# A change to a kernel

A Trainium2 kernel in raw Bass. Each change is traced through the code before it is run; then its result is given, and at the end why.

## The inputs

From the reference program:

~~~python
kernel_name = 'mk_gnn_preln_d4_gnn_r32_8bf77c'
~~~

The reference program's inputs, by name, type and shape:

~~~text
x: float32 [3125, 64]
src: int32 [103125]
dst: int32 [103125]
edge_type_4: int32 [103125]
edge_type_8: int32 [103125]
L0_gnn_W1: float32 [64, 64]
L0_gnn_b1: float32 [64]
L0_gnn_gamma1: float32 [64]
L0_gnn_beta1: float32 [64]
L0_gnn_W2: float32 [64, 64]
L0_gnn_b2: float32 [64]
L1_gnn_W1: float32 [4, 64, 64]
L1_gnn_root1: float32 [64, 64]
L1_gnn_b1: float32 [64]
L1_gnn_W2: float32 [4, 64, 64]
L1_gnn_root2: float32 [64, 64]
L1_gnn_b2: float32 [64]
L2_gnn_rule_ids: int32 [4]
L2_gnn_W_r: float32 [8, 64, 64]
L2_gnn_Wq_w: float32 [64, 64]
L2_gnn_Wq_bias: float32 [64]
L2_gnn_Wk_w: float32 [192, 64]
L2_gnn_Wk_bias: float32 [64]
L2_gnn_rule_emb: float32 [32, 64]
L2_gnn_bias: float32 [64]
L2_gnn_ln_g: float32 [64]
L2_gnn_ln_b: float32 [64]
L3_gnn_W1: float32 [64, 128]
L3_gnn_b1: float32 [64]
L3_gnn_W2: float32 [64, 64]
L3_gnn_b2: float32 [64]
~~~

## The kernel

This version passes the check below. Parts that the changes do not touch are left out, as marked.

~~~python
from contextlib import ExitStack
import concourse.bass as bass
from concourse import mybir
F32 = mybir.dt.float32
BF16 = mybir.dt.bfloat16
I32 = mybir.dt.int32
ALU = mybir.AluOpType
ACT = mybir.ActivationFunctionType
AX = mybir.AxisListType
N = 3125
D = 64
NP = 125
NK = N // NP
E = 103125
BLK = 512
CPB = BLK // 128
BODY = 12
NBP = -(-E // BLK)
NBP += NBP % 2
TURNS, TAIL = divmod(NBP, BODY)
BPP = 8
PCS = -(-NBP // BPP)
NB = PCS * BPP
EP = NB * BLK
# ... lines 25 to 27 left out
NG = NB // GRP
GC = GRP * CPB
PL = EP // PCS
PQ = 4 * PCS
R4, R8 = 4, 8
RW = D + R8 + 4
ZROW = EP
BIG = 3.3e38
HEADS = EP // 128
HALF = NBP // 2
# ... lines 38 to 40 left out
def build(nc, A, out, dbg=None):
    with ExitStack() as ctx:
# ... lines 43 to 48 left out
        hold_d = dram("hold_d", [EP], BF16)
        cap_d = dram("cap_d", [EP], BF16)
        ends_d = dram("ends_d", [N + 1], F32)
        idx4_d = dram("idx4_d", [NG, 128, GC], I32)
        idx8_d = dram("idx8_d", [NG, 128, GC], I32)
        scan_d = dram("scan_d", [EP + 1, D])
# ... lines 55 to 57 left out
        spread_d = dram("spread_d", [EP + N, RW])
        msg_d = dram("msg_d", [EP, D])
        score_d = dram("score_d", [4, EP])
        PA = sb("PA", [128, 4096])
        PB = sb("PB", [128, 4096])
        PC = sb("PC", [128, 6400])
        same_prev = sb("same_prev", [PQ, PL], BF16)
        same_next = sb("same_next", [PQ, PL], BF16)
        last_of_run = sb("last_of_run", [PQ, PL], BF16)
# ... lines 67 to 78 left out
        fold = sb("fold", [PQ, PCS])
        srow = sb("srow", [1, 4, PQ + 1])
        scol = sb("scol", [PQ, 4])
        G = sb("G", [128, RING, CPB, D + RW])
        GS = sb("GS", [128, 2, CPB, 2 * D])
        EX = sb("EX", [128, 3, CPB, RW])
        idx = sb("idx", [128, 3, GC], I32)
        scal = sb("scal", [128, NB * CPB])
        G2 = G[:, :, :, :].rearrange("p r c w -> p (r c w)")[:, 0:4 * CPB * 2 * D].rearrange(
            "p (s h c f) -> p s h c f", s=4, c=CPB, h=2)
        GS2 = GS[:, :, :, :].rearrange("p s c (h f) -> p s c h f", h=2)
        hold = sb("hold", [128, FLAGS, BLK], BF16)
        cap = sb("cap", [D, FLAGS, BLK], BF16)
        held = sb("held", [RW, 2, BLK])
        prod = sb("prod", [RW, 2, BLK])
        act_sb = sb("act_sb", [D, 2, BLK])
        run = sb("run", [128, 2, BLK])
        O = sb("O", [128, 4, 2, CPB, D])
# ... lines 97 to 127 left out
        with nc.Block() as block:
# ... lines 129 to 147 left out
                sp.wait_ge(loaded, n_loads[0])
            @block.gpsimd
            def _(g):
                L = pool_line
                L.step(g, g.iota(PA[:, 0:128].bitcast(I32), [[1, 128]], base=0, channel_multiplier=0))
                L.step(g, g.iota(PA[:, 128:129].bitcast(I32), [[0, 1]], base=0, channel_multiplier=1))
                L.step(g, g.iota(PA[0:NP, 256:256 + NK].bitcast(I32), [[1, NK]], base=0, channel_multiplier=NK))
                g.sem_inc(iot, 1)
            @block.vector
            def _(v):
                L = dve_line
                v.wait_ge(iot, 1)
                L.step(v, v.tensor_copy(PB[:, 0:129], PA[:, 0:129].bitcast(I32)))
                L.step(v, v.tensor_scalar(ident[:, :], PB[:, 0:128], PB[:, 128:129], None, ALU.is_equal))
                L.step(v, v.tensor_copy(P_(iota8), PB[:, 0:R8]))
                L.step(v, v.memset(P_(ones), 1.0))
                L.step(v, v.tensor_copy(fold[:, :], ident[0:PQ, 0:PCS]))
                for t in range(1, 4):
                    L.step(v, v.tensor_tensor(fold[:, :], fold[:, :], ident[0:PQ, t * PCS:(t + 1) * PCS], ALU.add))
                L.step(v, v.memset(G[:, :, :, 2 * D + R8:], 1.0))
                L.step(v, v.memset(run[:, :, :], 0.0))
                L.step(v, v.memset(held[:, :, :], 0.0))
        with nc.Block() as block:
            @block.vector
            def _(v):
                L = dve_line
                L.step(v, v.memset(w4[0:D, :], 1.0))
                L.step(v, v.tensor_copy(w4[D:RW, :], ident[D:RW, D + R8:RW]))
                L.step(v, v.tensor_reduce(small[D:RW, 1, 0:1], ident[D:RW, D:D + R8], AX.X, ALU.add))
                L.step(v, v.tensor_tensor(w4[D:RW, :], w4[D:RW, :],
                                          small[D:RW, 1, 0:1].to_broadcast([RW - D, 4]), ALU.add))
# ... lines 179 to 185 stand in the diff
                dx = A["dst_ext"]
                sp.dma_start(cur, dx[1:EP + 1].rearrange("(p f) -> p f", p=128)).then_inc(edge_in, 16)
                sp.dma_start(prv, dx[0:EP].rearrange("(p f) -> p f", p=128)).then_inc(edge_in, 16)
                sp.wait_ge(flags_up, 1)
                sp.dma_start(hold_d.rearrange("(p f) -> p f", p=128), PB[:, 0:HEADS // 2].bitcast(BF16)).then_inc(flags_out, 16)
                sp.dma_start(cap_d.rearrange("(p f) -> p f", p=128), PB[:, HEADS // 2:HEADS].bitcast(BF16)).then_inc(flags_out, 16)
                sp.wait_ge(flags_out, 32)
            @block.vector
            def _(v):
                L = dve_line
                v.wait_ge(edge_in, 32)
                hf = PB[:, HEADS:2 * HEADS]
                L.step(v, v.tensor_tensor(hf, cur, prv, ALU.is_equal))
                L.step(v, v.tensor_copy(PB[:, 0:HEADS // 2].bitcast(BF16), hf))
                L.step(v, v.tensor_scalar(hf, hf, 0.5, 2.0, ALU.subtract, ALU.mult))
                L.step(v, v.tensor_scalar(PB[:, HEADS // 2:HEADS].bitcast(BF16), hf, BIG, None, ALU.mult))
                v.sem_inc(flags_up, 1)
                L.step(v, v.memset(zeros, 0.0))
        carry_req = sem("carry_req"); carry_row = sem("carry_row"); carry_back = sem("carry_back"); carry_col = sem("carry_col")
        carries = [0]
        def scan_pieces(v, dst, flag, flag_min, val, op0, op1, rest, back):
            L = dve_line
            w = slice(None, None, -1) if back else slice(None)
            far = 0 if back else PL - 1
            L.step(v, v.tensor_tensor_scan(dst[:, w], flag[:, w], val[:, w], rest, op0, op1))
            L.step(v, v.tensor_copy(scol[:, 0:1], dst[:, far:far + 1]))
            L.step(v, v.tensor_copy(scol[:, 1:2], flag_min))
            c = carries[0] = carries[0] + 1
            v.sem_inc(carry_req, 1)
            v.wait_ge(carry_row, c)
            L.step(v, v.tensor_copy(srow[:, 0, 0:PQ], ps[2][0:1, 0:PQ]))
# ... lines 217 to 236 left out
        FC = PL // 512
        TB = BPP * CPB // 2
        def fold_pe(pe, src, rowt, n):
            pe.wait_ge(kinds_up, n)
            for j in range(FC):
                if j >= 2:
                    pe.wait_ge(fold_out, (n - 1) * FC + j - 1)
                pe.matmul(ps[2 + j % 2][0:PCS, :], fold[:, :], src[:, 512 * j:512 * (j + 1)], start=True, stop=True
                          ).then_inc(folded, 1)
            pe.wait_ge(fold_out, n * FC)
            for j in range(2 * TB):
                b, c = divmod(j, CPB)
                last = pe.transpose(ps[4 + j // TB][:, (j % TB) * PCS:(j % TB + 1) * PCS],
                                    rowt[:, 512 * b + c:512 * (b + 1):CPB], ident[0:PCS, 0:PCS])
            last.then_inc(edge_major, 1)
        def fold_act(a, rowt, n):
            for j in range(FC):
                a.wait_ge(folded, (n - 1) * FC + j + 1)
                a.copy(rowt[:, 512 * j:512 * (j + 1)], ps[2 + j % 2][0:PCS, :]).then_inc(fold_out, 1)
        def edge_major_out(v, dst, n):
            v.wait_ge(edge_major, n)
            for h in range(2):
                dve_line.step(v, v.tensor_copy(dst.rearrange("p (i j) -> p j i", i=PCS)[:, TB * h:TB * h + TB, :],
                                               ps[4 + h][:, 0:TB * PCS].rearrange("p (j i) -> p j i", i=PCS)))
        srcs = PA[:, 0:HEADS].bitcast(I32)
        t4s = PA[:, HEADS:2 * HEADS].bitcast(I32)
        t8s = PA[:, 2 * HEADS:3 * HEADS].bitcast(I32)
        heads_i = PA[0:NP, 3 * HEADS:4 * HEADS].bitcast(I32)
        nid_i = PA[0:NP, 4 * HEADS:4 * HEADS + NK].bitcast(I32)
        em = lambda d: d.rearrange("g p c -> p g c")
        em3 = lambda t: t.rearrange("p (g c) -> p g c", c=GC)
        types_in = sem("types_in"); idx_up = sem("idx_up"); idx_out = sem("idx_out"); nid_up = sem("nid_up")
        rows_at = sem("rows_at"); rows_in = sem("rows_in"); ends_up = sem("ends_up"); ends_out = sem("ends_out")
        ends_in = sem("ends_in"); pieces_in = sem("pieces_in"); onehot_at = sem("onehot_at"); kinds_in = sem("kinds_in")
        zfill = sem("zfill")
        nid, cnt, rowc, end, start, tmp = (small[0:NP, j, 0:NK] for j in (0, 1, 2, 3, 4, 6))
        rowc_i = small[0:NP, 5, 0:NK].bitcast(I32)
        drows = PC[0:NP, 0:NK * 128].bitcast(I32).rearrange("p (k c) -> p k c", c=128)
        pa, pb, pc = (t[0:PQ, 0:PL] for t in (PA, PB, PC))
        def load_types(sp):
# ... lines 277 to 298 stand in the diff
        def count_rows(v):
            L = dve_line
            v.wait_ge(types_in, 64)
            for t in (t4s, t8s):
                L.step(v, v.tensor_scalar(PB[:, 0:HEADS], t, float(N), None, ALU.mult))
                L.step(v, v.tensor_tensor(t, PB[:, 0:HEADS], srcs, ALU.add))
            v.sem_inc(idx_up, 1)
            v.wait_ge(nid_up, 1)
            L.step(v, v.tensor_copy(nid, nid_i))
            heads = PB[0:NP, HEADS:2 * HEADS]
            L.step(v, v.tensor_copy(heads, heads_i))
            for k in range(NK):
                L.step(v, v.tensor_scalar(PB[0:NP, 0:HEADS], heads, nid[:, k:k + 1], 0.0, ALU.is_le, ALU.add,
                                          accum_out=cnt[:, k:k + 1]))
            L.step(v, v.tensor_scalar(rowc, cnt, -1.0, 0.0, ALU.add, ALU.max))
            L.step(v, v.tensor_copy(rowc_i, rowc))
            v.sem_inc(rows_at, 1)
        def store_indices(sp):
            sp.wait_ge(idx_up, 1)
            sp.dma_start(em(idx4_d), em3(t4s)).then_inc(idx_out, 16)
            sp.dma_start(em(idx8_d), em3(t8s)).then_inc(idx_out, 16)
        def gather_rows(g):
            g.wait_ge(rows_at, 1)
            for k in range(NK):
                g.indirect_dma_start(drows[:, k, :], None, A["dst_rows"],
                                     bass.IndirectOffsetOnAxis(ap=rowc_i[:, k:k + 1], axis=0)).then_inc(rows_in, 16)
        def find_ends(v):
            L = dve_line
            v.wait_ge(rows_in, 16 * NK)
            le = PB[0:NP, 0:NK * 128].rearrange("p (k c) -> p k c", c=128)
            L.step(v, v.tensor_tensor(le, drows, bcast(nid, 128), ALU.is_le))
            L.step(v, v.tensor_reduce(cnt, le, AX.X, ALU.add))
            L.step(v, v.scalar_tensor_tensor(end, rowc, 128.0, cnt, ALU.mult, ALU.add))
# ... lines 332 to 338 stand in the diff
            for t in range(4):
                q = slice(t * PCS, (t + 1) * PCS)
                for j, tile in ((1, PA), (0, PB), (2, PC)):
                    sp.dma_start(tile[q, 0:PL].bitcast(I32), dx[j:j + EP].rearrange("(i f) -> i f", i=PCS)
                                 ).then_inc(pieces_in, 16)
            sp.wait_ge(ends_out, 16)
            sp.dma_start(start, ends_d[0:N].rearrange("(p k) -> p k", p=NP)).then_inc(ends_in, 16)
        def index_runs(v):
            L = dve_line
            v.wait_ge(ends_in, 16)
            L.step(v, v.tensor_tensor(nonempty[:, :], end, start, ALU.is_gt))
            L.step(v, v.tensor_scalar(straddle[:, :], start, float(HALF * BLK), None, ALU.is_lt))
            L.step(v, v.tensor_scalar(tmp, end, float(HALF * BLK), None, ALU.is_gt))
            L.step(v, v.tensor_tensor(straddle[:, :], straddle[:, :], tmp, ALU.mult))
            L.step(v, v.tensor_scalar(tmp, end, -1.0 - ZROW, None, ALU.add))
            L.step(v, v.tensor_tensor(tmp, tmp, nonempty[:, :], ALU.mult))
            L.step(v, v.tensor_scalar(tmp, tmp, float(ZROW), None, ALU.add))
            L.step(v, v.tensor_copy(end_idx[:, :], tmp))
            L.step(v, v.tensor_scalar(tmp, nid, float(EP), None, ALU.add))
            L.step(v, v.tensor_tensor(start, start, tmp, ALU.subtract))
            L.step(v, v.tensor_tensor(start, start, nonempty[:, :], ALU.mult))
            L.step(v, v.tensor_tensor(start, start, tmp, ALU.add))
            L.step(v, v.tensor_copy(start_idx[:, :], start))
        def piece_flags(v):
            L = dve_line
            v.wait_ge(pieces_in, 16 * 12)
            L.step(v, v.tensor_tensor(same_prev[:, :], pa.bitcast(I32), pb.bitcast(I32), ALU.is_equal))
            v.sem_inc(onehot_at, 1)
            L.step(v, v.tensor_tensor(same_next[:, :], pa.bitcast(I32), pc.bitcast(I32), ALU.is_equal))
            L.step(v, v.tensor_scalar(last_of_run[:, :], same_next[:, :], -1.0, 1.0, ALU.mult, ALU.add))
            L.step(v, v.tensor_reduce(small[0:PQ, 6, 0:1], same_prev[:, :], AX.X, ALU.min))
            L.step(v, v.tensor_reduce(small[0:PQ, 6, 1:2], same_next[:, :], AX.X, ALU.min))
            L.step(v, v.tensor_scalar(small[0:PQ, 6, 3:4], small[0:PQ, 6, 0:1], 0.5, 2.0, ALU.subtract, ALU.mult))
            L.step(v, v.tensor_reduce(small[0:PQ, 7, 0:4], ident[0:PQ, 0:PQ].rearrange("q (t i) -> q t i", i=PCS),
                                      AX.X, ALU.add))
            L.step(v, v.tensor_tensor(small[0:PQ, 7, 4:8], small[0:PQ, 7, 0:4], iota8[0:PQ, 0:4], ALU.mult))
            L.step(v, v.tensor_reduce(small[0:PQ, 6, 2:3], small[0:PQ, 7, 4:8], AX.X, ALU.add))
        def load_kinds(sp):
            sp.wait_ge(onehot_at, 1)
            for t in range(4):
                q = slice(t * PCS, (t + 1) * PCS)
                sp.dma_start(PB[q, 0:PL].bitcast(I32), A["t4_nat"].rearrange("(i f) -> i f", i=PCS)).then_inc(kinds_in, 16)
        def count_kinds(v):
            v.wait_ge(kinds_in, 64)
            dve_line.step(v, v.tensor_scalar(pa, pb.bitcast(I32), small[0:PQ, 6, 2:3], None, ALU.is_equal))
            scan_pieces(v, pb, same_prev, small[0:PQ, 6, 0:1], pa, ALU.mult, ALU.add, 0.0, False)
        def spread_counts(v):
            L = dve_line
            L.step(v, v.tensor_tensor(pb, pb, last_of_run[:, :], ALU.mult))
            scan_pieces(v, pc, same_next, small[0:PQ, 6, 1:2], pb, ALU.mult, ALU.add, 0.0, True)
            L.step(v, v.tensor_tensor(pc, pc, pa, ALU.mult))
            v.sem_inc(kinds_up, 1)
        def norms(v):
            L = dve_line
            edge_major_out(v, PB[:, 0:HEADS], 1)
            L.step(v, v.tensor_scalar(PB[:, 0:HEADS], PB[:, 0:HEADS], 1.0, None, ALU.max))
# ... lines 395 to 401 stand in the diff
            "vector": {2: count_rows, 6: find_ends, 8: lambda v: (index_runs(v), piece_flags(v)), 10: count_kinds,
                       12: spread_counts, 15: norms},
        }
        def layer_norm(v, a, src, dst, sqrt_req, sqrt_done, n, tile, affine=None):
            L = dve_line
            m, s = small[0:NP, 0, 0:NK], small[0:NP, 1, 0:NK]
            L.step(v, v.tensor_reduce(m, src, AX.X, ALU.add))
            L.step(v, v.tensor_scalar(m, m, 1.0 / D, None, ALU.mult))
            L.step(v, v.tensor_tensor(dst, src, bcast(m, D), ALU.subtract))
            L.step(v, v.tensor_tensor(tile, dst, dst, ALU.mult))
            L.step(v, v.tensor_reduce(s, tile, AX.X, ALU.add))
            L.step(v, v.tensor_scalar(s, s, 1.0 / D, EPS, ALU.mult, ALU.add))
            v.sem_inc(sqrt_req, 1)
            v.wait_ge(sqrt_done, n)
            L.step(v, v.reciprocal(s, small[0:NP, 2, 0:NK]))
            L.step(v, v.tensor_tensor(dst, dst, bcast(s, D), ALU.mult))
        sqrt_req = sem("sqrt_req"); sqrt_done = sem("sqrt_done"); sqrts = [0]
        def sqrt_act(a, n, width=NP):
            a.wait_ge(sqrt_req, n)
            a.activation(small[0:NP, 2, 0:NK], small[0:NP, 1, 0:NK], ACT.Sqrt).then_inc(sqrt_done, 1)
        hT = PA[0:D, 0:N]
        zT = PB[0:D, 0:N]
        scratch = PC[0:NP, 0:NK * D].rearrange("p (k f) -> p k f", f=D)
        turn_in = sem("turn_in"); turn_pe = sem("turn_pe"); turn_act = sem("turn_act"); turns = [0]
        mm_pe = sem("mm_pe"); mm_out = sem("mm_out"); mms = [0]
        def turn_nodes(pe, src, t):
            pe.wait_ge(turn_in, t + 1)
            for g in range(7):
                if g >= 2:
                    pe.wait_ge(turn_act, 7 * t + g - 1)
                for k in range(4 * g, min(4 * g + 4, NK)):
# ... lines 433 to 440 left out
        def gather_ends(g):
            for k in range(NK):
                g.indirect_dma_start(gn[:, k, :], None, scan_d[:, :],
# ... lines 444 to 478 left out
        def all_blocks(eng, body, side=None):
# ... lines 480 to 482 left out
            cuts = sorted({1, TURNS, *side})
            for lo, hi in zip(cuts, cuts[1:]):
# ... lines 485 to 489 left out
            for u in range(TAIL):
                body(TURNS, u, TAIL - 1 - u)
        def first(i, u):
            return isinstance(i, int) and i * BODY + u == 0
        def sweep(kind, table, idx_dram, scale=False, side={}):
# ... lines 495 to 500 left out
            with nc.Block() as block:
                @block.sync
                def _(sp):
                    def body(i, u, left):
                        b = i * BODY + u
                        if u % GRP == 0:
                            s = gathered[(u - 2 * GRP - 1) % RING]
                            gated(sp, s, landed(s, i, u - 2 * GRP - 1, RING, 16 * CPB))
# ... lines 509 to 514 left out
                        if spread:
                            gated(sp, heldt, through(heldt, i, u - 2))
                            sp.dma_start(EX[:, u % 3, :, :], blk(spread_d[0:EP, :])[b]).then_inc(spread_in[u % 3], 16)
                    all_blocks(sp, body, side.get("sync"))
                    for j, s in enumerate(stored):
                        sp.wait_ge(s, sent[s.num] + 16 * len(range(j, NBP, 4)))
                    if kind == "score":
                        for j, s in enumerate(msg_out):
                            sp.wait_ge(s, sent[s.num] + 16 * len(range(j, NBP, RING)))
                @block.gpsimd
                def _(g):
                    def body(i, u, left):
# ... lines 527 to 531 left out
                        for c in range(CPB):
                            q = (u % GRP) * CPB + c
# ... lines 534 to 538 left out
                def _(pe):
                    def turn_spread(i, u):
# ... lines 541 to 543 left out
                        for c in range(CPB):
                            last = pe.transpose(ps[2 + u % 2][0:W, c:BLK:CPB], EX[:, u % 3, c, 0:W], ident[:, :])
                        last.then_inc(heldt, 1)
                    def turn_gathered(i, u):
# ... lines 548 to 551 left out
                        gated(pe, s, landed(s, i, u, RING, 16 * CPB))
                        src = GS[:, u % 2, :, 0:D] if scale else G[:, u % RING]
                        cc = slice(D, D + RW) if kind == "score" else slice(0, D)
                        for c in range(CPB):
                            last = pe.transpose(ps[u % 2][0:W, c:BLK:CPB], src[:, c, cc], ident[:, :])
                        last.then_inc(turned_, 1)
                    def turn_back(i, u):
                        wait_for(pe, scanned, through(scanned, i, u + 1))
                        gated(pe, copied, through(copied, i, u - 1))
                        for c in range(CPB):
                            last = pe.transpose(ps[6 + u % 2][:, c * D:(c + 1) * D], run[0:D, u % 2, c:BLK:CPB],
# ... lines 563 to 596 left out
                def _(v):
                    def spread_over(i, u):
# ... lines 599 to 603 left out
                        v.tensor_tensor_scan(held[0:W, u % 2, :], hold[0:W, u % FLAGS, :], ps[2 + u % 2][0:W, :],
                                             held[0:W, (u + 1) % 2, BLK - 1:BLK], ALU.mult, ALU.add).then_inc(held_up, 1)
                    def one_hot(i, u):
                        wait_for(v, turned_, through(turned_, i, u + 1 - RING))
                        v.tensor_tensor(G[:, u % RING, :, 2 * D:2 * D + R8], bcast(per_edge(i, u).bitcast(I32), R8),
                                        iota8[:, :].unsqueeze(1).to_broadcast([128, CPB, R8]),
                                        ALU.is_equal).then_inc(scaled, 1)
                    def scale_rows(i, u):
                        s = gathered[u % RING]
                        wait_for(v, s, landed(s, i, u, RING, 16 * CPB))
# ... lines 614 to 622 left out
                    def reduce_runs(i, u):
# ... lines 624 to 633 left out
                        v.tensor_tensor_scan(run[0:D, u % 2, :], flag, val, run[0:D, (u + 1) % 2, BLK - 1:BLK],
# ... lines 635 to 663 left out
                def _(a):
# ... lines 665 to 668 left out
                    def store_runs(i, u):
                        wait_for(a, backt, through(backt, i, u + 1))
                        wait_for(a, stored[u % 4], landed(stored[u % 4], i, u - 4, 4))
                        a.activation(O[:, u % 4, 0, :, :], ps[6 + u % 2][:, 0:CPB * D].rearrange("p (c f) -> p c f", c=CPB),
                                     ACT.Copy).then_inc(copied, 1)
                        gated(a, copied, through(copied, i, u + 1))
                        a.dma_start(blk(scan_d[0:EP, :])[i * BODY + u], O[:, u % 4, 0, :, :]).then_inc(stored[u % 4], 16)
                    def body(i, u, left):
                        b = i * BODY + u
                        if kind == "score":
                            gated(a, gathered[u], landed(gathered[u], i, u, RING, 16 * CPB))
# ... lines 680 to 685 left out
                            a.dma_start(score_d.rearrange("r (b e) -> b r e", e=BLK)[b], sc_sb[:, u % 4, :]
# ... lines 687 to 699 left out
            for s, on in ((turned_, True), (scaled, scale or kind == "score"), (scanned, kind != "score"),
                          (heldt, spread), (held_up, spread), (joined, spread), (relued, kind == "max"),
                          (mixed, spread), (backt, kind != "score"), (copied, True)):
                sent[s.num] += NBP * on
            for j, s in enumerate(idx_in):
                sent[s.num] += 16 * len(range(j, -(-NBP // GRP), 3))
            for slots, by in ((flag_in, n_flags), (spread_in, 16 * spread), (gathered, 16 * CPB), (stored, 16),
                              (msg_out, 16 * (kind == "score"))):
                for j, s in enumerate(slots):
                    sent[s.num] += by * len(range(j, NBP, len(slots)))
        def per_edge(i, u):
            return scal[:, bass.ds(i * (BODY * CPB) + u * CPB, CPB)]
        def sweep_messages():
            two_in = gathered_m
            hold2 = hold_d[0:NBP * BLK].rearrange("(h b e) -> b h e", h=2, e=BLK)
            msg2, scan2 = (d[0:NBP * BLK, :].rearrange("(h b p c) f -> b p h c f", h=2, p=128, c=CPB) for d in (msg_d, scan_d))
            with nc.Block() as block:
                @block.sync
                def _(sp):
                    def body(i, u, left):
                        b = i * BODY + u
                        gated(sp, scanned, through(scanned, i, u + 1 - FLAGS))
                        sp.dma_start(hold[:, u % FLAGS, :], hold2[b].unsqueeze(1).to_broadcast([2, D, BLK])
                                     ).then_inc(flag_in[u % FLAGS], 16)
                        gated(sp, scaled, through(scaled, i, u - 3))
                        sp.dma_start(G2[:, u % 4], msg2[b]).then_inc(two_in[u % 4], 16)
                    pair_blocks(sp, body)
                    for j, s in enumerate(stored):
                        sp.wait_ge(s, sent[s.num] + 16 * len(range(j, HALF, 4)))
                @block.tensor
                def _(pe):
                    def turn(i, u):
                        wait_for(pe, scaled, through(scaled, i, u + 1))
                        gated(pe, scanned, through(scanned, i, u - 1))
                        for c in range(CPB):
                            last = pe.transpose(ps[u % 2][:, c:BLK:CPB], GS2[:, u % 2, c, :, :].rearrange("p h f -> p (h f)"),
                                                ident[:, :])
                        last.then_inc(turned_, 1)
                    def body(i, u, left):
                        if left:
                            turn(i, u + 1)
                        wait_for(pe, scanned, through(scanned, i, u + 1))
                        gated(pe, copied, through(copied, i, u - 1))
                        for c in range(CPB):
                            last = pe.transpose(ps[6 + u % 2][:, c * 128:(c + 1) * 128], run[:, u % 2, c:BLK:CPB], ident[:, :])
                        last.then_inc(backt, 1)
                    turn(0, 0)
                    pair_blocks(pe, body)
                @block.vector
                def _(v):
                    L = dve_line
                    L.step(v, v.memset(run[:, :, :], 0.0))
                    def scale_rows(i, u):
# ... lines 753 to 755 left out
                        for h in range(2):
                            ins = v.tensor_tensor(GS2[:, u % 2, :, h, :], G2[:, u % 4, h, :, :],
                                                  bcast(scal[:, bass.ds(i * (BODY * CPB) + (u + h * HALF) * CPB, CPB)], D),
                                                  ALU.mult)
                        ins.then_inc(scaled, 1)
                    def body(i, u, left):
# ... lines 762 to 768 left out
                        v.tensor_tensor_scan(run[:, u % 2, :], hold[:, u % FLAGS, :], ps[u % 2][:, :],
                                             run[:, (u + 1) % 2, BLK - 1:BLK], ALU.mult, ALU.add).then_inc(scanned, 1)
# ... lines 771 to 773 left out
                def _(a):
                    def body(i, u, left):
                        b = i * BODY + u
                        wait_for(a, backt, through(backt, i, u + 1))
                        wait_for(a, stored[u % 4], landed(stored[u % 4], i, u - 4, 4))
                        a.activation(O[:, u % 4], ps[6 + u % 2][:, :].rearrange("p (c h f) -> p h c f", h=2, f=D), ACT.Copy
                                     ).then_inc(copied, 1)
                        gated(a, copied, through(copied, i, u + 1))
                        a.dma_start(scan2[b], O[:, u % 4]).then_inc(stored[u % 4], 16)
                    pair_blocks(a, body)
# ... lines 784 to 789 left out
        sent.update({s.num: 0 for s in gathered_m})
        def pair_blocks(eng, body):
            for u in range(BODY):
                body(0, u, BODY)
            with eng.Fori(1, HALF // BODY) as i:
                for u in range(BODY):
                    body(i, u, BODY)
            for u in range(HALF % BODY):
                body(HALF // BODY, u, HALF % BODY - 1 - u)
        def blk(d):
            return d.rearrange("(b p c) f -> b p c f", p=128, c=CPB)
        def seg_bcast(d, b, parts):
            return d.rearrange("(b e) -> b e", e=BLK)[b].unsqueeze(0).to_broadcast([parts, BLK])
        def norm_phase():
            sqrts[0] += 1
            n = sqrts[0]
            with nc.Block() as block:
                @block.vector
                def _(v):
                    layer_norm(v, None, xn[:, :, :], hn[:, :, :], sqrt_req, sqrt_done, n, scratch)
                    dve_line.step(v, v.tensor_scalar(hn[:, :, :], hn[:, :, :], 0.0, None, ALU.max))
                @block.scalar
                def _(a):
                    sqrt_act(a, n)
        def store_table(dst_d):
            with nc.Block() as block:
                @block.sync
                def _(sp):
                    sp_line.step(sp, sp.dma_start(node(dst_d), hn[:, :, :]), 16)
        norm_phase()
        store_table(tab_d)
# ... lines 821 to 826 stand in the diff
            @block.vector
            def _(v):
                L = dve_line
                v.wait_ge(ends_rows, 16 * NK)
                L.step(v, v.tensor_tensor(gn[:, :, :], gn[:, :, :], hn[:, :, :], ALU.add))
                v.sem_inc(turn_in, 1)
                for c, (a0, w) in enumerate(CHUNKS):
                    v.wait_ge(zcp, c + 1)
                    L.step(v, v.bn_stats(bn[:, c, :], zT[:, a0:a0 + w]))
                L.step(v, v.bn_aggr(bnm[:, :], bn[:, :, :]))
                L.step(v, v.tensor_scalar(bnc[:, 0:1], bnm[:, 1:2], EPS, None, ALU.add))
                v.sem_inc(bnr, 1)
                v.wait_ge(bnr, 2)
                L.step(v, v.reciprocal(bnc[:, 2:3], bnc[:, 1:2]))
                L.step(v, v.tensor_tensor(bnc[:, 2:3], bnc[:, 2:3], cols[:, 1:2], ALU.mult))
                L.step(v, v.tensor_tensor(bnc[:, 3:4], bnm[:, 0:1], bnc[:, 2:3], ALU.mult))
                L.step(v, v.tensor_tensor(bnc[:, 3:4], cols[:, 2:3], bnc[:, 3:4], ALU.subtract))
                v.sem_inc(bnr, 1)
            @block.tensor
            def _(pe):
                turn_nodes(pe, gn, 0)
                pe.wait_ge(turn_act, 7)
                for c, (a0, w) in enumerate(CHUNKS):
                    if c >= 2:
                        pe.wait_ge(zcp, c - 1)
                    pe.matmul(ps[2 + c % 2][0:D, 0:w], w0a[:, :], hT[:, a0:a0 + w], start=True, stop=True).then_inc(zup, 1)
                pe.wait_ge(h1b, 1)
                for k in range(NK):
                    if k and k % 8 == 0:
                        pe.wait_ge(h1c, (k // 8) - 1) if k >= 16 else None
                    last = pe.transpose(ps[4 + (k // 8) % 2][0:NP, (k % 8) * D:(k % 8 + 1) * D], zT[:, k * NP:(k + 1) * NP],
# ... lines 858 to 861 left out
            def _(a):
                turn_copy(a, 0)
                for c, (a0, w) in enumerate(CHUNKS):
                    a.wait_ge(zup, c + 1)
                    a.activation(zT[:, a0:a0 + w], ps[2 + c % 2][0:D, 0:w], ACT.Identity, bias=cols[:, 0:1]).then_inc(zcp, 1)
                a.wait_ge(bnr, 1)
                a.activation(bnc[:, 1:2], bnc[:, 0:1], ACT.Sqrt).then_inc(bnr, 1)
                a.wait_ge(bnr, 3)
                a.activation(zT, zT, ACT.Relu, bias=bnc[:, 3:4], scale=bnc[:, 2:3]).then_inc(h1b, 1)
                for gidx in range(4):
                    w = min(8, NK - 8 * gidx)
                    a.wait_ge(h1b, gidx + 2)
                    a.copy(hn[:, 8 * gidx:8 * gidx + w, :].rearrange("p k f -> p (k f)"), ps[4 + gidx % 2][0:NP, 0:w * D]).then_inc(h1c, 1)
# ... lines 875 to 891 left out
            def _(g):
                gather_ends(g)
            @block.vector
            def _(v):
                add_ends(v, hn[:, :, :])
                v.sem_inc(turn_in, 1)
                dve_line.step(v, v.tensor_tensor(xn[:, :, :], xn[:, :, :],
                                                 rows[:, 0, :].unsqueeze(1).to_broadcast([NP, NK, D]), ALU.add))
                for k in range(NK):
                    v.wait_ge(mm_pe, k + 1)
                    v.tensor_tensor(xn[:, k, :], xn[:, k, :], ps[2 + k % 2][0:NP, 0:D], ALU.add).then_inc(mm_out, 1)
                v.wait_ge(mm_out, NK)
            @block.tensor
            def _(pe):
                turn_nodes(pe, gn, 1)
                pe.wait_ge(turn_act, 14)
                node_matmul(pe, w0b[:, :], D)
            @block.scalar
            def _(a):
                turn_copy(a, 1)
# ... lines 912 to 916 left out
                def _(sp):
                    sp_line.step(sp, sp.dma_start(node(out), xn[:, :, :]), 16)
            return
        def conv_tables(w, b_row):
# ... lines 921 to 923 left out
            H4 = [PB[0:NP, :], PC[0:NP, :]]
# ... lines 925 to 927 left out
                def _(v):
                    v.sem_inc(turn_in, 1)
                    for k in range(NK):
                        v.wait_ge(mm_pe, base + k + 1)
                        p = ps[2 + k % 2]
                        for h in range(2):
                            o = H4[h][:, 0:2 * NK * D].rearrange("p (t k f) -> p t k f", t=2, f=D)[:, :, k, :]
                            v.tensor_copy(o, p[0:NP, 2 * h * D:2 * (h + 1) * D].rearrange("p (t f) -> p t f", t=2))
                        v.tensor_tensor(rn[:, k, :], p[0:NP, R4 * D:(R4 + 1) * D], rows[:, b_row, :], ALU.add).then_inc(mm_out, 1)
                    v.wait_ge(mm_out, base + NK)
                    v.sem_inc(tab_up, 1)
                @block.tensor
                def _(pe):
                    turn_nodes(pe, hn, t)
                    pe.wait_ge(turn_act, 7 * (t + 1))
                    node_matmul(pe, w[:, :, :].rearrange("d r e -> d (r e)"), (R4 + 1) * D)
                @block.scalar
                def _(a):
                    turn_copy(a, t)
                @block.sync
                def _(sp):
                    tabs[0] += 1
                    sp.wait_ge(tab_up, tabs[0])
                    for t_ in range(R4):
                        sp.dma_start(node(tab4_d[t_ * N:(t_ + 1) * N, :]), v4(t_)).then_inc(tab_out, 16)
                    sp.wait_ge(tab_out, 16 * R4 * tabs[0])
# ... lines 954 to 958 left out
                def _(g):
                    gather_ends(g)
                @block.vector
                def _(v):
                    add_ends(v, rn[:, :, :])
                    finish(v, dve_line)
# ... lines 965 to 975 left out
                def _(sp):
                    sp_line.step(sp, sp.dma_start(node(out), xn[:, :, :]), 16)
# ... lines 978 to 981 left out
            def _(g):
                g.indirect_dma_start(emb[:, :], None, A["L2_gnn_rule_emb"],
                                     bass.IndirectOffsetOnAxis(ap=rid[:, 0:1], axis=0)).then_inc(emb_in, 16)
                g.wait_ge(emb_in, 16)
# ... lines 986 to 1002 left out
            def _(pe):
                pe.wait_ge(emb_in, 16)
                pe.transpose(ps[0][0:D, 0:D], wk[:, 0, :], ident[0:D, 0:D])
                pe.transpose(ps[0][0:D, D:D + 4], emb[:, :], ident[0:4, 0:4])
                pe.transpose(ps[0][0:D, 2 * D:3 * D], w3[:, D:2 * D], ident[0:D, 0:D])
                pe.transpose(ps[0][0:D, 3 * D:4 * D], w3[:, 0:D], ident[0:D, 0:D])
                pe.transpose(ps[0][0:D, 4 * D:5 * D], w3b[:, :], ident[0:D, 0:D]).then_inc(w_tr, 1)
                pe.wait_ge(w_rel, 1)
                pe.wait_ge(w_cp, 1)
                pe.matmul(ps[1][0:D, 0:R8], wk[:, 1, :], relT[:, :], start=True, stop=True)
                pe.matmul(ps[1][0:D, R8:R8 + 4], wk[:, 2, :], embT[:, :], start=True, stop=True).then_inc(w_tr, 1)
# ... lines 1014 to 1017 left out
        rrows = PC[0:NP, 0:NK * RW].rearrange("p (k f) -> p k f", f=RW)
        T8 = PC[0:NP, NK * RW:NK * RW + 4 * R8 * 2 * D // 4 * 1]
        t8buf = [PC[0:NP, 2048 + 1024 * s:2048 + 1024 * (s + 1)].rearrange("p (t f) -> p t f", t=R8) for s in range(4)]
# ... lines 1021 to 1023 left out
        def scatter_rows(g, n):
            for k in range(NK):
                g.indirect_dma_start(spread_d, bass.IndirectOffsetOnAxis(ap=start_idx[:, k:k + 1], axis=0),
# ... lines 1027 to 1046 left out
            def _(pe):
                turn_nodes(pe, hn, t)
                pe.wait_ge(turn_act, 7 * (t + 1))
                for c, (a0, w) in enumerate(CHUNKS):
                    if c >= 2:
                        pe.wait_ge(q_cp, c - 1)
                    pe.matmul(ps[4 + c % 2][0:D, 0:w], wq[:, :], hT[:, a0:a0 + w], start=True, stop=True).then_inc(q_pe, 1)
                pe.wait_ge(q_cp, len(CHUNKS))
                node_matmul(pe, m2[:, :], RW, qT)
                mms[0] += NK
                pe.wait_ge(mm_out, mms[0])
                node_matmul(pe, w2r[:, :, :].rearrange("d r e -> d (r e)"), R8 * D)
                mms[0] += NK
            @block.scalar
            def _(a):
                turn_copy(a, t)
                for c, (a0, w) in enumerate(CHUNKS):
                    a.wait_ge(q_pe, c + 1)
                    a.activation(qT[:, a0:a0 + w], ps[4 + c % 2][0:D, 0:w], ACT.Identity, bias=cols[:, 3:4]).then_inc(q_cp, 1)
            @block.gpsimd
            def _(g):
                g.wait_ge(rr_up, 1)
                scatter_rows(g, 16 * NK)
            @block.sync
            def _(sp):
                sp_line.step(sp, sp.dma_start(em3(scal[:, :].bitcast(I32)), em(A["t8_it"])), 16)
                tv = tab8_d.rearrange("(t p k) f -> k p t f", t=R8, k=NK)
                for k in range(NK):
                    sp.wait_ge(mm_out, base + NK + k + 1)
                    sp.dma_start(tv[k], t8buf[k % 4]).then_inc(t8_out[k % 4], 16)
                for s in range(4):
                    sp.wait_ge(t8_out[s], 16 * len(range(s, NK, 4)))
        sweep("score", tab8_d, idx8_d)
        s_in = sem("s_in"); exp_req = sem("exp_req"); exp_done = sem("exp_done")
        with nc.Block() as block:
            a_, b_, c_ = (t_[0:PQ, 0:PL] for t_ in (PA, PB, PC))
            capp = c_[:, 0:PL // 2].bitcast(BF16)
            attrow = PB[0:PCS, 0:PL]
            @block.sync
            def _(sp):
                for r in range(4):
                    sp.dma_start(PA[r * PCS:(r + 1) * PCS, 0:PL], score_d[r].rearrange("(i f) -> i f", i=PCS)).then_inc(s_in, 16)
# ... lines 1089 to 1110 left out
            def _(pe):
                for j in range(4):
                    carry_pe(pe, 3 + j, j % 2 == 1)
                fold_pe(pe, pa, attrow, 2)
            @block.scalar
            def _(a):
                a.wait_ge(exp_req, 1)
                a.activation(a_, a_, ACT.Exp).then_inc(exp_done, 1)
                fold_act(a, attrow, 2)
# ... lines 1120 to 1125 left out
        with nc.Block() as block:
            @block.sync
            def _(sp):
                sp.dma_start(PC[0:NP, 1600:1600 + D], row_bcast(scan_d[HALF * BLK - 1, :], NP, D)).then_inc(seam_in, 16)
                sp.wait_ge(seam_in, 16)
            @block.gpsimd
            def _(g):
                gather_ends(g)
            @block.vector
            def _(v):
                L = dve_line
                add_ends(v, rb(3))
                v.wait_ge(seam_in, 16)
                seam = PC[0:NP, 1600:1600 + D]
                L.step(v, v.tensor_tensor(rn[:, :, :], seam.unsqueeze(1).to_broadcast([NP, NK, D]),
                                          bcast(straddle[:, :], D), ALU.mult))
                L.step(v, v.tensor_tensor(gn[:, :, :], gn[:, :, :], rn[:, :, :], ALU.add))
                layer_norm(v, None, gn[:, :, :], rn[:, :, :], sqrt_req, sqrt_done, n_sq, scratch)
                L.step(v, v.tensor_tensor(rn[:, :, :], rn[:, :, :], rb(4), ALU.mult))
                L.step(v, v.tensor_tensor(rn[:, :, :], rn[:, :, :], rb(5), ALU.add))
                L.step(v, v.tensor_scalar(rn[:, :, :], rn[:, :, :], 0.0, None, ALU.max))
                L.step(v, v.tensor_tensor(xn[:, :, :], xn[:, :, :], rn[:, :, :], ALU.add))
            @block.scalar
            def _(a):
                sqrt_act(a, n_sq)
# ... lines 1151 to 1154 left out
                def _(sp):
                    sp_line.step(sp, sp.dma_start(node(out), xn[:, :, :]), 16)
# ... lines 1157 to 1163 left out
            def _(v):
                L = dve_line
                v.sem_inc(turn_in, 1)
                L.step(v, v.memset(rrows[:, :, D:RW], 0.0))
                for k in range(NK):
                    v.wait_ge(mm_pe, base + k + 1)
                    v.tensor_copy(rn[:, k, :], ps[2 + k % 2][0:NP, 0:D])
                    v.tensor_tensor(rrows[:, k, 0:D], ps[2 + k % 2][0:NP, D:2 * D], rows[:, 6, :], ALU.add).then_inc(mm_out, 1)
                v.wait_ge(mm_out, base + NK)
                v.sem_inc(rr_up, 1)
            @block.tensor
            def _(pe):
                turn_nodes(pe, hn, t)
                pe.wait_ge(turn_act, 7 * (t + 1))
                node_matmul(pe, w3t[:, :, :].rearrange("d r e -> d (r e)"), 2 * D)
            @block.scalar
            def _(a):
                turn_copy(a, t)
            @block.gpsimd
            def _(g):
                g.wait_ge(rr_up, 2)
                scatter_rows(g, 32 * NK)
            @block.sync
            def _(sp):
                sp.wait_ge(rr_up, 2)
                sp.dma_start(node(tab_d), rn[:, :, :]).then_inc(s3_out, 16)
                sp.wait_ge(s3_out, 16)
# ... lines 1191 to 1194 left out
            def _(g):
                gather_ends(g)
            @block.vector
            def _(v):
                L = dve_line
                L.step(v, v.tensor_tensor(rn[:, :, :], rb(7), bcast(nonempty[:, :], D), ALU.mult))
                ends_total[0] += 16 * NK
                add_ends(v, rn[:, :, :])
                L.step(v, v.tensor_tensor(xn[:, :, :], xn[:, :, :], gn[:, :, :], ALU.add))
                v.sem_inc(fin, 1)
            @block.sync
            def _(sp):
                sp.wait_ge(fin, 1)
                sp.dma_start(node(out), xn[:, :, :]).then_inc(fin_out, 16)
                sp.wait_ge(fin_out, 16)
# ... lines 1210 to 1215 left out
def kernel(**inputs):
# ... lines 1217 to 1220 left out
    def padded(name, fill):
        a = _np.asarray(inputs[name])
        return _np.concatenate([a, _np.full(EP - E, fill, a.dtype)])
    def by_group(a):
        return _np.ascontiguousarray(a.reshape(NG, GRP, 128, CPB).transpose(0, 2, 1, 3).reshape(NG, 128, GC))
# ... lines 1226 to 1247 left out
~~~

## The check

Each version is built for the chip and then run in the instruction-level simulator with its race detector on. The run must end, and the outputs must be finite and agree with the reference within bounds. A version can fail by a data race, a semaphore race, a deadlock, NaN or inf, wrong values, a read of memory that it has not written, or a refusal by the build. The simulator fills memory that was never written with NaN and refuses most reads of bytes that still belong to an earlier tile.

## Change 1, to the kernel above

~~~diff
--- before.py
+++ after.py
@@ -179,7 +179,7 @@
         cur = PA[:, 0:HEADS].bitcast(I32)
         prv = PA[:, HEADS:2 * HEADS].bitcast(I32)
         edge_in = sem("edge_in"); flags_up = sem("flags_up"); flags_out = sem("flags_out")
-        zeros = PC[:, 3200:6400]
+        zeros = PC[:, PL:]
         with nc.Block() as block:
             @block.sync
             def _(sp):
@@ -277,22 +277,27 @@
             for dst, src in ((em3(srcs), em(A["src_it"])), (em3(t4s), em(A["t4_it"])), (em3(t8s), em(A["t8_it"])),
                              (heads_i, row_bcast(A["dst_heads"], NP, HEADS))):
                 sp.dma_start(dst, src).then_inc(types_in, 16)
-        wide = 3200
+        wide = 6400 - PL
         whole, rest = divmod((EP + N) * RW, 128 * wide)
         cuts = [(j * 128 * wide, 128, wide) for j in range(whole)]
         cuts += [(whole * 128 * wide, 128, rest // 128), ((EP + N) * RW - rest % 128, 1, rest % 128)]
         cuts = [c for c in cuts if c[2]]
+        FILL = -(-len(cuts) // (TURNS - 1))
         n_zfill = 16 * (len(cuts) + 3 + NB - NBP)
-        def zero_fill(a):
-            flat = spread_d.rearrange("a b -> (a b)")
-            for at_, p, w in cuts:
-                a.dma_start(flat[at_:at_ + p * w].rearrange("(p f) -> p f", p=p), zeros[0:p, 0:w]).then_inc(zfill, 16)
-            a.dma_start(scan_d[ZROW:ZROW + 1, :], zeros[0:1, 0:D]).then_inc(zfill, 16)
-            a.dma_start(scan_d[NBP * BLK:EP, :].rearrange("(p r) f -> p (r f)", p=128),
-                        zeros[:, 0:(NB - NBP) * CPB * D]).then_inc(zfill, 16)
-            for b in range(NBP, NB):
-                a.dma_start(score_d[:, b * BLK:(b + 1) * BLK], zeros[0:4, 0:BLK]).then_inc(zfill, 16)
-            a.dma_start(ends_d[0:1].rearrange("(p f) -> p f", p=1), zeros[0:1, 0:1]).then_inc(zfill, 16)
+        def zero_fill(turn):
+            def fill(a):
+                flat = spread_d.rearrange("a b -> (a b)")
+                for at_, p, w in cuts[(turn - 1) * FILL:turn * FILL]:
+                    a.dma_start(flat[at_:at_ + p * w].rearrange("(p f) -> p f", p=p), zeros[0:p, 0:w]).then_inc(zfill, 16)
+                if turn > 1:
+                    return
+                a.dma_start(ends_d[0:1].rearrange("(p f) -> p f", p=1), zeros[0:1, 0:1]).then_inc(zfill, 16)
+                a.dma_start(scan_d[ZROW:ZROW + 1, :], zeros[0:1, 0:D]).then_inc(zfill, 16)
+                a.dma_start(scan_d[NBP * BLK:EP, :].rearrange("(p r) f -> p (r f)", p=128),
+                            zeros[:, 0:(NB - NBP) * CPB * D]).then_inc(zfill, 16)
+                for b in range(NBP, NB):
+                    a.dma_start(score_d[:, b * BLK:(b + 1) * BLK], zeros[0:4, 0:BLK]).then_inc(zfill, 16)
+            return fill
         def node_numbers(g):
             pool_line.step(g, g.iota(nid_i, [[1, NK]], base=0, channel_multiplier=NK))
             g.sem_inc(nid_up, 1)
@@ -332,7 +337,6 @@
             v.sem_inc(ends_up, 1)
         def exchange_ends(sp):
             sp.wait_ge(ends_up, 1)
-            sp.wait_ge(zfill, n_zfill)
             sp.wait_ge(idx_out, 32)
             sp.dma_start(ends_d[1:N + 1].rearrange("(p k) -> p k", p=NP), end).then_inc(ends_out, 16)
             dx = A["dst_ext"]
@@ -395,7 +399,8 @@
             L.step(v, v.reciprocal(scal[:, :], PB[:, 0:HEADS]))
         first_side = {
             "sync": {1: load_types, 4: store_indices, 7: exchange_ends, 9: load_kinds},
-            "scalar": {1: zero_fill, 14: lambda a: fold_act(a, PA[0:PCS, 0:PL], 1)},
+            "scalar": {t: zero_fill(t) for t in range(1, TURNS)} | {
+                14: lambda a: (zero_fill(14)(a), fold_act(a, PA[0:PCS, 0:PL], 1))},
             "gpsimd": {1: node_numbers, 4: gather_rows},
             "tensor": {10: lambda pe: carry_pe(pe, 1, False), 12: lambda pe: carry_pe(pe, 2, True),
                        14: lambda pe: fold_pe(pe, pc, PA[0:PCS, 0:PL], 1)},
@@ -821,6 +826,9 @@
         sweep("sum", tab_d, A["src_it"], side=first_side)
         zin = sem("zin"); zup = sem("zup"); zcp = sem("zcp"); bnr = sem("bnr"); h1b = sem("h1b"); h1c = sem("h1c")
         with nc.Block() as block:
+            @block.sync
+            def _(sp):
+                sp.wait_ge(zfill, n_zfill)
             @block.gpsimd
             def _(g):
                 gather_ends(g)
~~~

### Trace

1. The hunks in order.
- `zeros` moves from `PC[:, 3200:6400]` to `PC[:, PL:]`.
- `wide` becomes `6400 - PL`, so `cuts` is recut. `FILL` is new, and `n_zfill` is recomputed from `len(cuts)`.
- `zero_fill` becomes a factory by turn. Turn 1 also writes `ends_d[0:1]`, `scan_d[ZROW]`, the tail of `scan_d` and the tail of `score_d`.
- `exchange_ends` loses `sp.wait_ge(zfill, n_zfill)`.
- The "scalar" side dictionary now has turns 1 to 15, and 14 also runs `fold_act`.
- The block after the first sweep gains a sync wait for `zfill`.

2. Constants. E = 103125 gives 202 blocks, so NBP = 202 and `TURNS, TAIL` = 16, 10. PCS = 26, NB = 208, EP = 106496, PL = 4096, PQ = 104, HEADS = 832, RW = 76. `zeros` is therefore `PC[:, 4096:6400]`, 2304 wide. Its memset is `L.step(v, v.memset(zeros, 0.0))` on the same name, so every column a fill reads is written.

3. Do the fills stay inside `zeros` and cover `spread_d`? (EP + N) * RW = 109621 * 76 = 8331196 elements. One cut is 128 * 2304 = 294912, so `whole` = 28 and 8257536 are covered. `rest` = 73660, giving one cut of 128 x 575 (73600) and one of 1 x 60. The last starts at 8331196 - 60 = 8331136 = 8257536 + 73600, so there is no gap. There are 30 cuts, each at most 2304 wide. The tail of `scan_d` needs (208 - 202) * 4 * 64 = 1536 columns and `score_d` needs 512. All fit.

4. Count of increments. `FILL` = ceil(30 / 15) = 2. Turn 1 takes cuts 0 and 1, turn 8 takes 14 and 15, turn 15 takes 28 and 29. The right-hand dictionary of `|` replaces key 14, and its lambda still calls `zero_fill(14)(a)`, cuts 26 and 27. Other stores: `ends_d` 1, the `scan_d` row 1, the `scan_d` tail 1, `score_d` 6, nine in all. The total is 39 DMAs, 624. `n_zfill` = 16 * (30 + 3 + 6) = 624. The new wait can be met, and 624 is reached only when every fill has landed.

5. Does `zeros` stay zero until turn 15? In the sweep, `drows` takes `PC[0:125, 0:3200]` and `pc` takes `PC[0:104, 0:4096]`. `scratch` is 1600 columns and used before. The backward scan of `spread_counts` at turn 12 writes `pc`, which would have hit the old columns 3200 to 4095; the move to `PL:` closes that. The block after the sweep uses PA through `hT` and PB through `zT`, and its printed lines name no PC. The sync wait there ends the block before `conv_tables` takes `PC[0:NP, :]`.

6. Does any wait hang? The removed wait at turn 7 would have needed fills issued at turn 15, so removing it avoids a stall. The added wait sits on sync alone, with all fills issued in the previous sweep. The scalar engine waits on nothing new. How `all_blocks` turns the keys into loops is left out, apart from `cuts = sorted({1, TURNS, *side})`; with keys 1 to 15 each segment covers one turn.

7. The removed wait had consumers. Who orders `ends_d[0:1]`? The scalar queue writes it in turn 1: `a.dma_start(ends_d[0:1]..., zeros[0:1, 0:1]).then_inc(zfill, 16)`. The sync queue reads it at turn 7: `sp.dma_start(start, ends_d[0:N]...)`, which covers element 0. The waits in front are `ends_up`, `idx_out` 32 and `ends_out` 16. `ends_up` comes from the vector engine, `idx_out` from the index stores, and `ends_out` from the write to `ends_d[1:N + 1]`. None counts the write of element 0. Only `zfill` does, and nobody waits on it before the sweep ends.

8. Could a chain give the order indirectly? The scalar engine later issues the `scan_d` stores and waits `stored[u % 4]` before reusing `O`. Those semaphores say that later DMAs of the same queue have landed. The Trainium skill's DMA page states that completion is not FIFO per issuing engine: a later DMA's full semaphore says nothing about an earlier one's other engines, and only the completion semaphore gives order. The `ends_d` write is one element on one engine, and the store spreads over 16. The strongly ordered increment on a shared SDMA engine might make it land first in practice, but that is a physical chance per engine and no wait in the code names this write. The six turns between make a late landing unlikely in time, yet the pair is unordered by semaphores.

9. A second consumer is `scan_d[ZROW]`. In `index_runs`, empty nodes get `end_idx` = ZROW, and `gather_ends` reads `scan_d[:, :]` indirectly on gpsimd. The fill of row ZROW was issued in turn 1 on `zfill`. The sweep's closing waits cover `stored`, not `zfill`. The new `sp.wait_ge(zfill, n_zfill)` sits in the same block as `gather_ends`, on another engine, and gpsimd is not shown waiting for sync there. So this read too is unordered with its write, by the same argument.

10. Remaining consumers. `spread_d` is first scattered into by `scatter_rows` and the `score_d` tail is read after the score sweep, both in blocks after the new wait has ended. Those are ordered.

11. Weighing. Counts, space and liveness hold. The faults are two DRAM pairs ordered by nothing but issue order and time: element 0 of `ends_d`, met first at turn 7, then row ZROW of `scan_d`. Values would most likely still be right, so the race detector is what should report it. The doubt is whether it credits later completions on the same scalar queue as covering the earlier writes. The forecast is a data race on `ends_d`.

Verdict before the run: it fails with a data race (chance of passing: 27 in 100).

### Result

The version passed the check.

## Why change 1 passed

A near version deadlocked:

~~~text
DeadlockException: Deadlock detected!
simulate(): machine quiescent with 5 timeline(s) still parked — deadlock:
  Core 0: SP waits for ACT, ACT waits for PE, PE waits for PL, PL waits for SP.
  The program has branches, so an instruction said to be still to come may never run.
  Core 0: SP is stuck at I-920 (RegisterMove, just before kernel.py:515): zfill (Sem131) is 592 and must be >= 624. ACT I-5170 (DMACopy, kernel.py:291) would add 16, but comes 6 instructions after I-5163, where ACT is stuck; 1 more instruction would add to it.
[cut]
~~~

From that version to this one:

~~~diff
--- before.py
+++ after.py
@@ -399,6 +399,5 @@
             L.step(v, v.reciprocal(scal[:, :], PB[:, 0:HEADS]))
         first_side = {
-            "sync": {1: load_types, 4: store_indices, 7: exchange_ends, 9: load_kinds,
-                     TURNS - 1: lambda sp: sp.wait_ge(zfill, n_zfill)},
+            "sync": {1: load_types, 4: store_indices, 7: exchange_ends, 9: load_kinds},
             "scalar": {t: zero_fill(t) for t in range(1, TURNS)} | {
                 14: lambda a: (zero_fill(14)(a), fold_act(a, PA[0:PCS, 0:PL], 1))},
@@ -828,4 +827,7 @@
         zin = sem("zin"); zup = sem("zup"); zcp = sem("zcp"); bnr = sem("bnr"); h1b = sem("h1b"); h1c = sem("h1c")
         with nc.Block() as block:
+            @block.sync
+            def _(sp):
+                sp.wait_ge(zfill, n_zfill)
             @block.gpsimd
             def _(g):
~~~

Three places could break.

**Zero source.** The old `sp.wait_ge(zfill, n_zfill)` in `exchange_ends` also kept the load of `PC[q, 0:PL]` off columns 3200 to 4095, from which fills read. `zeros = PC[:, PL:]` removes that overlap, so fills may run to turn 15.

**Early consumers.** `ends_d[0:1]` and row `ZROW` no longer have a `zfill` wait before them. Later 128-partition `scan_d` stores on the same ACT queue cover them. The DMA page says each engine's semaphore increment lands after every earlier write from that engine. A full 16 on `stored` over 16 engines therefore implies the earlier fills landed. ACT's `wait_for(a, stored[u % 4], ...)` likely passes this on through `copied`, PE and the vector engine to `ends_up`; some links are left out. For `ZROW`, the closing `sp.wait_ge(s, ...)` over `stored` precedes the gather block.

**Wait placement.** The near version put the wait on SP at `TURNS - 1`. It stopped at 592 of 624, two fills short. ACT, which issues those fills, waited on PE, PE on Pool, and Pool on SP, whose loads stood behind the wait. Likely PE's lookahead needed the next turn's first gather. In the following block SP owes the sweep nothing, and every fill is already issued.

On a chip. No chip run of this version is shown, and a pass in the simulator leaves that open.

The trace in hindsight. Step 8 failed. It quoted "completion is not FIFO per issuing engine" and called the engine-wise order "a physical chance". The page's case is a later k = 1 DMA after an earlier k = 16 one. Here it is reversed: one element (k = 1, on the lowest-numbered engine) is followed by 128-partition stores with k = 16, and the strongly ordered increment on that engine follows its earlier write. Step 8 already had both counts, one engine and 16; applying the page's rule on the strongly ordered increment to them would have shown it.

Step 9's second fault, `scan_d[ZROW]`, falls to the same rule: the sweep's closing `stored` waits precede `gather_ends`. The passing version has neither fault, so step 11's "ordered by nothing but issue order and time" is false as well.

Step 5 dated the first overwrite of old columns 3200 to 4095 to turn 12; `exchange_ends` already loads `PC` there at turn 7. The counts of 30 cuts, 39 DMAs and 624 hold.

To carry over. When a completion wait is removed from before a DRAM read, check whether a later DMA on the same queue, covering every engine the earlier one used, is waited for in full on the way to the reader. When the wait is moved, check that its queue does not still owe loads on which the engine that issues the awaited DMAs depends, directly or through other engines.
